# A change to a kernel

A Trainium2 kernel in raw Bass. Each change is traced through the code before it is run; then its result is given, and at the end why.

## The inputs

From the reference program:

~~~python
kernel_name = 'mk_adj_preln_d2_adj_r2_c40eba'
_drawn_inputs = setup_inputs
def setup_inputs(seed: int=0):
    np.random.seed(seed)
    _w = jnp.asarray
    def _rec_inputs():
        import jax
        import jax.numpy as jnp
        _gk = jax.random.key(seed)
        x = -0.0002037 + 1 * jax.random.normal(jax.random.fold_in(_gk, 1), (5000, 128), jnp.float32)
        _a = jax.random.bernoulli(jax.random.fold_in(_gk, 2), 0.0032, (5000, 5000))
        _af = _a.astype(jnp.float32)
        adj = _af
        return (x, adj)
    x, adj = _rec_inputs()
    def _L0_gnn_setup():
        import jax, jax.numpy as jnp
        import numpy as np
        N = 5000
        F = 128
        C = 16
        AL = 0.1
        EPS = 1e-12
        key = jax.random.key(seed)
        k1, k2, k3, k4 = jax.random.split(key, 4)
        A = (jax.random.uniform(k1, (N, N)) > 0.99).astype(jnp.float32)
        x = jax.random.normal(k2, (N, F), dtype=jnp.float32)
        h0 = jax.random.normal(k3, (N, F), dtype=jnp.float32)
        labels = jax.random.randint(k4, (N,), 0, C)
        y = jax.nn.one_hot(labels, C, dtype=jnp.float32)
        return {'input': x, 'A': A, 'h0': h0, 'y': y}
    _L0_gnn_all = _L0_gnn_setup()
    _L0_gnn_in = {k: v for k, v in _L0_gnn_all.items() if k in ('h0', 'y')}
    del _L0_gnn_all
    def _L1_gnn_setup():
        import jax, jax.numpy as jnp
        import numpy as np
        N = 4096
        D = 128
        ALPHA = 0.2
        NEG_INF = -9000000000000000.0
        key = jax.random.key(seed)
        k1, k2, k3, k4, k5, k6 = jax.random.split(key, 6)
        inputs = jax.random.normal(k1, (N, D), dtype=jnp.float32)
        adj = (jax.random.uniform(k2, (N, N)) < 32.0 / N).astype(jnp.float32)
        adj = jnp.maximum(adj, jnp.eye(N, dtype=jnp.float32))
        cmt_weight = jax.random.uniform(k3, (N, 1), dtype=jnp.float32)
        W = jax.random.normal(k4, (D, D), dtype=jnp.float32) * (1.0 / np.sqrt(D))
        a1 = jax.random.normal(k5, (D, 1), dtype=jnp.float32) * 0.1
        a2 = jax.random.normal(k6, (D, 1), dtype=jnp.float32) * 0.1
        return {'inputs': inputs, 'adj': adj, 'cmt_weight': cmt_weight, 'W': W, 'a1': a1, 'a2': a2}
    _L1_gnn_all = _L1_gnn_setup()
    _L1_gnn_in = {k: v for k, v in _L1_gnn_all.items() if k in ('cmt_weight', 'W', 'a1', 'a2')}
    del _L1_gnn_all
    return {'x': x, 'adj': adj, 'L0_gnn_h0': _L0_gnn_in['h0'], 'L0_gnn_y': _L0_gnn_in['y'], 'L1_gnn_cmt_weight': _L1_gnn_in['cmt_weight'], 'L1_gnn_W': _L1_gnn_in['W'], 'L1_gnn_a1': _L1_gnn_in['a1'], 'L1_gnn_a2': _L1_gnn_in['a2']}
def setup_inputs(seed=0):
    import zlib
    import numpy as np
    out = dict(_drawn_inputs(seed))
    spreads = {}
    factors = {'L1_gnn_a1': 3.676}
    for name, (base, spread) in spreads.items():
        noise = np.random.default_rng([zlib.crc32(name.encode()), seed]).standard_normal(out[name].shape)
        drawn = base * np.exp(spread * noise) if base else spread * noise
        out[name] = jnp.asarray(drawn.astype(out[name].dtype))
    for name, factor in factors.items():
        out[name] = (out[name] * factor).astype(out[name].dtype)
    return out
~~~

## The kernel

This version passes the check below. Parts that the changes do not touch are left out, as marked.

~~~python
from contextlib import ExitStack
import concourse.bass as bass
from concourse import mybir
ALU = mybir.AluOpType
ACT = mybir.ActivationFunctionType
F32 = mybir.dt.float32
F16 = mybir.dt.float16
BF16 = mybir.dt.bfloat16
U8 = mybir.dt.uint8
AX = mybir.AxisListType
RMAX = bass.bass_isa.ReduceOp.max
P = 128
N = 5000
F = 128
C = 16
GROUPS = 10
GR = N // GROUPS
T = 4
ST = (GR - P) // (T - 1)
DUP = P - ST
NT = GROUPS * T
GW = T * P
HALF = GROUPS // 2
SLOTS = 5
EPS = 1e-5
L1_EPS = 1e-12
H_SCALE = 1024.0
B_SCALE = 16384.0
SLOPE = 0.2
MIX = 0.9
PAIRS = NT // 2
FIRST = 2 * T
EARLY = NT - T
EARLY_PAIRS = 2
TAIL = (range(0, T - 1), range(T - 1, T))
NEG_ACT = (5,9,13)
F1 = F + 1
TW = 2 * F1 + 1
HT_STEPS, WH_STEPS = (26, 28), (30, 32)
def graph_layers(nc, x, adj, h0, y, w, a1, a2, out, spill, f1_dram):
    with ExitStack() as ctx:
        def sb(name, shape, dt=F32):
            return ctx.enter_context(nc.sbuf_tensor(name, shape, dt))
        def sem(name):
            return ctx.enter_context(nc.semaphore(name))
# ... lines 46 to 60 left out
        def at(lo, n, dt=F32):
            v = arena[:, lo:lo + n]
            return v if dt == F32 else v.bitcast(dt)
        hm = at(0, NT * TW, F16).rearrange("p (k c) -> p k c", k=NT)
        wh = at(0, NT * TW).rearrange("p (k c) -> p k c", k=NT)[:, :, F1:TW]
        xm = hm[:, :, 0:4 * F1].rearrange("p k (m h c) -> p k m h c", m=2, h=2)
        yt = at(10360, 2560, F16)
        abuf = at(12920, 5000, BF16).rearrange("p (s t c) -> p s t c", s=SLOTS, t=T)
        gbuf = at(17920, 1024, F16).rearrange("p (s c) -> p s c", s=4)
        za = at(18944, 1024).rearrange("p (s t c) -> p s t c", s=2, t=T)
        zb = za[:, 0]
        hT = at(19968, 512)
        h0buf = za[:, 1]
        early = mask[:, HALF - 1].rearrange("p k c -> p (k c)")[:, 0:4 * 1000].bitcast(F32)
        ystage = early[:, 0:NT * C].rearrange("p (k c) -> p k c", k=NT)
        wraw, wT, araw = early[:, 640:768], early[:, 768:896], early[:, 896:898]
        stats = stage[:, 0:NT * 6].rearrange("p (k c) -> p k c", k=NT)
        f1b = at(10360, HALF * GW)
        vbuf = at(12920, 2048, BF16).rearrange("p (s j c) -> p s j c", s=4, j=2)
        mpos = at(14968, 2048, BF16).rearrange("p (s j c) -> p s j c", s=4, j=2)
        mneg = at(17016, 2048, BF16).rearrange("p (s j c) -> p s j c", s=4, j=2)
        raw = [v.rearrange("p (t h c) -> p t h c", t=T, h=2)
               for v in (stage[:, :], at(19064, T * 2 * F1))]
        hsb = at(19064, P)
        f1t = [at(12408 + P * i, P) for i in range(2)]
        bcol, dcol, bwc, dwc, sc, ac, cc = (at(20096 + NT * i, NT) for i in range(7))
        mw = at(20416, P)
        pm, gm, sm, hs1 = at(20550, 2), at(20554, 2), at(20558, 8), at(20568, 1)
        f12 = at(20620, 2 * NT)
        f1c, f2c = f12[:, 0:NT], f12[:, NT:2 * NT]
        hsum, top, nf2 = at(20700, 3 * GROUPS), at(20730, 2 * GROUPS), at(20750, NT)
        sums_a = stage[:, 0:T * (F + F1)].rearrange("p (t c) -> p t c", t=T)
        num = raw[0][:, :, 0, :]
        zs = stage[:, :].rearrange("p (t m c) -> p t m c", t=T, m=2)
        ps = ctx.enter_context(nc.psum_tensor("ps", [P, 8, 512], F32))
        bT = [ps[:, b, :].bitcast(BF16)[:, 0:GW] for b in (0, 1)]
        bP = ps[:, 1, :]
        bY = [ps[:, b, :] for b in (2, 3)]
        acc_a = ps[:, 4:8, 0:F + F1]
        acc_b = ps[:, :, 0:2 * F1].rearrange("p (t m) c -> p t m c", m=2)
        x_in = [sem(f"x_in{g}") for g in range(GROUPS)]
        y_in, w_in = sem("y_in"), sem("w_in")
        const_set, ident_set, identb_set = sem("const_set"), sem("ident_set"), sem("identb_set")
        dve_step, pool_step = sem("dve_step"), sem("pool_step")
        yt_raw, yt_set = sem("yt_raw"), sem("yt_set")
        wT_raw, wT_set, wa_raw, wx_set = sem("wT_raw"), sem("wT_set"), sem("wa_raw"), sem("wx_set")
        stats_set, var_set, std_set = sem("stats_set"), sem("var_set"), sem("std_set")
        za_set, za_split, h_set = sem("za_set"), sem("za_split"), sem("h_set")
        h0_in, h0_added = sem("h0_in"), sem("h0_added")
        adj_in = [sem(f"adj_in{i}") for i in range(SLOTS)]
        blk_t, blk_y = sem("blk_t"), sem("blk_y")
        mask_set, g_set = sem("mask_set"), sem("g_set")
        group_done, staged_a, summed_a = sem("group_done"), sem("staged_a"), sem("summed_a")
        x1_set, spilled = sem("x1_set"), sem("spilled")
        var1_set, std1_set, zb_set = sem("var1_set"), sem("std1_set"), sem("zb_set")
        ht_raw, ht_set, wh_raw, wh_out = sem("ht_raw"), sem("ht_set"), sem("wh_raw"), sem("wh_out")
        hs_set, f1t_raw, f1t_set, f1_out, f1_in = (
            sem("hs_set"), sem("f1t_raw"), sem("f1t_set"), sem("f1_out"), sem("f1_in"))
        hsb_set, mean_raw, mw_set = sem("hsb_set"), sem("mean_raw"), sem("mw_set")
        pm_set, gm_set, sm_set, bd_set = sem("pm_set"), sem("gm_set"), sem("sm_set"), sem("bd_set")
        row_set, ac_set, bw_set = sem("row_set"), sem("ac_set"), sem("bw_set")
        zx_set, zx_hi, xm_set = sem("zx_set"), sem("zx_hi"), sem("xm_set")
        neg_step = sem("neg_step")
        reloaded, v_set = sem("reloaded"), sem("v_set")
        mp_set, mn_set, m_used = sem("mp_set"), sem("mn_set"), sem("m_used")
        tile_done, evac, fin = sem("tile_done"), sem("evac"), sem("fin")
        none_set, mean_in, rec_b = sem("none_set"), sem("mean_in"), sem("rec_b")
        relu_set, stage_free = sem("relu_set"), sem("stage_free")
        prep, top_set = sem("prep"), sem("top_set")
        out_ready, out_done = sem("out_ready"), sem("out_done")
        dve_turn, f12_set = sem("dve_turn"), sem("f12_set")
        def rows(src, row0, width, col0=0, ncols=None):
            v = src[bass.ds(row0, GR), :] if not isinstance(row0, int) else src[row0:row0 + GR, :]
            return bass.AP(tensor=v.tensor, offset=v.offset + col0,
                           ap=[[width, P], [ST * width, T], [1, ncols or width]])
        def of_turn(q):
            return (q + HALF) % GROUPS
        def dsn(i, n):
            return slice(i, i + n) if isinstance(i, int) else bass.ds(i, n)
        def one(v, i):
            return v[:, dsn(i, 1)].rearrange("p k c -> p (k c)")
        block = ctx.enter_context(nc.Block())
        @block.sync
        def _(sp):
            def load_f1(q):
                flat = f1_dram[of_turn(q) * T:(of_turn(q) + 1) * T, :]
                sp.dma_start(f1b[:, q % HALF * GW:(q % HALF + 1) * GW],
                             bass.AP(tensor=flat.tensor, offset=flat.offset, ap=[[0, P], [1, GW]])
                             ).then_inc(f1_in, 16)
            for g in range(GROUPS):
                sp.dma_start(xs[:, g * T:(g + 1) * T, :], rows(x, g * GR, F)).then_inc(x_in[g], 16)
            for g in range(GROUPS):
                if g:
                    sp.wait_ge(h0_added, g)
                else:
                    sp.wait_ge(h_set, GROUPS)
                sp.dma_start(h0buf, rows(h0, g * GR, F)).then_inc(h0_in, 16)
                if g < HALF:
                    sp.wait_ge(mask_set, (g + 1) * NT)
# ... lines 160 to 167 left out
                    sp.wait_ge(f1_in, q * 16)
                load_f1(q)
            sp.wait_ge(f1t_set, 2)
            sp.dma_start(f1_dram[EARLY:NT, :], f1t[1][0:NT - EARLY, :]).then_inc(f1_out, 16)
            sp.wait_ge(f1_out, 32)
            sp.wait_ge(f1_in, (HALF - 1) * 16)
            load_f1(HALF - 1)
            for q in range(GROUPS):
                if q < HALF:
                    sp.wait_ge(v_set, (q + 1) * PAIRS)
                    sp.dma_start(mask[:, q].rearrange("p k c -> p (k c)"), spill[q]).then_inc(reloaded, 16)
                    sp.wait_ge(f1_in, (q + HALF) * 16)
                    load_f1(q + HALF)
                    sp.wait_ge(reloaded, (q + 1) * 16)
                if q == HALF - 1:
                    done = range(HALF)
                elif q >= HALF:
                    done = (q,)
                else:
                    done = ()
                for d in done:
                    sp.wait_ge(out_ready, d + (len(TAIL) if d == GROUPS - 1 else 1))
                    g = (d + HALF) % GROUPS
                    o = out[g * GR:(g + 1) * GR, :]
                    sp.dma_start(bass.AP(tensor=o.tensor, offset=o.offset,
                                         ap=[[F, ST], [ST * F, T], [1, F]]),
                                 xs[0:ST, g * T:(g + 1) * T, :]).then_inc(out_done, 16)
                    sp.dma_start(out[g * GR + T * ST:(g + 1) * GR, :], xs[ST:P, g * T + T - 1, :]
                                 ).then_inc(out_done, 16)
            sp.wait_ge(out_done, 16 * 2 * GROUPS)
        @block.gpsimd
        def _(pool):
            nc.gpsimd.memset(ident[:], 0.0).then_inc(pool_step, 1)
            nc.gpsimd.memset(identb[:], 0.0).then_inc(pool_step, 1)
            nc.gpsimd.memset(const[:, 0:1], EPS).then_inc(const_set, 1)
            nc.gpsimd.memset(const[:, 1:2], -2.0).then_inc(const_set, 1)
            pool.wait_ge(pool_step, 2)
            for i, done in ((ident, ident_set), (identb, identb_set)):
                nc.gpsimd.affine_select(out=i[:], in_=i[:], compare_op=ALU.not_equal, fill=1.0,
                                        base=0, pattern=[[-1, P]], channel_multiplier=1).then_inc(done, 1)
            nc.gpsimd.memset(const[:, 3:4], 1.0).then_inc(const_set, 1)
            pool.wait_ge(x_in[4], 16)
            def load(g, i):
                pool.dma_start(abuf[:, i % SLOTS], rows(adj, g * GR, N, i * GR, GR)
                               ).then_inc(adj_in[i % SLOTS], 16)
            def add_parts(p):
                pool.wait_ge(staged_a, p * 2 + 2)
                nc.gpsimd.tensor_tensor(sums_a[:, :, 0:F], sums_a[:, :, 0:F], sums_a[:, :, F1:F + F1],
                                        ALU.add).then_inc(summed_a, 1)
            def low_h(c):
                pool.wait_ge(za_split, 2 * c + 2)
                hg = hm[:, c * T:(c + 1) * T]
                nc.gpsimd.tensor_tensor(hg[:, :, F1:F + F1], za[:, c % 2], hg[:, :, 0:F], ALU.subtract
                                        ).then_inc(h_set, 1)
            for i in range(SLOTS):
                load(0, i)
            low_h(0)
            for i in range(GROUPS):
                if i + 1 < GROUPS:
                    low_h(i + 1)
                pool.wait_ge(blk_t, (i + 1) * T)
                load(0 if i + SLOTS < GROUPS else 1, (i + SLOTS) % GROUPS)
            add_parts(0)
            with pool.Fori(1, GROUPS - 1) as g:
                for i in range(GROUPS):
                    pool.wait_ge(blk_t, g * NT + (i + 1) * T)
                    load(g if i + SLOTS < GROUPS else g + 1, (i + SLOTS) % GROUPS)
                add_parts(g)
            for i in range(SLOTS):
                pool.wait_ge(blk_t, (GROUPS - 1) * NT + (i + 1) * T)
                load(GROUPS - 1, i + SLOTS)
            add_parts(GROUPS - 1)
            for i in range(2):
                pool.wait_ge(pm_set, i + 1)
                nc.gpsimd.partition_all_reduce(gm[:, i:i + 1], pm[:, i:i + 1], P, RMAX).then_inc(gm_set, 1)
            pool.wait_ge(bw_set, 1)
            for c in range(GROUPS):
                if c:
                    pool.wait_ge(xm_set, c)
                nc.gpsimd.tensor_tensor(
                    zs[:, :, 1, :], wh[:, c * T:(c + 1) * T, 0:F1],
                    dwc[:, c * T:(c + 1) * T].unsqueeze(2).to_broadcast([P, T, F1]), ALU.mult
                    ).then_inc(zx_set, 1)
        @block.tensor
        def _(pe):
            pe.wait_ge(ident_set, 1)
            pe.wait_ge(y_in, 16 * T)
            for g in range(GROUPS):
                if g >= 2:
                    pe.wait_ge(yt_set, g - 1)
                for t in range(T):
                    last = nc.tensor.transpose(ps[0:C, g % 2, t * P:(t + 1) * P],
                                               ystage[:, g * T + t, :], ident[:])
                last.then_inc(yt_raw, 1)
            pe.wait_ge(w_in, 48)
            nc.tensor.transpose(ps[:, 4, 0:F], wraw, ident[:]).then_inc(wT_raw, 1)
            pe.wait_ge(wT_set, 1)
            nc.tensor.matmul(ps[:, 5, 0:2], wT, araw, start=True, stop=True).then_inc(wa_raw, 1)
            def fill(g, k, lead=False):
                i = k // T
                if k % T == 0:
                    pe.wait_ge(adj_in[i % SLOTS], g * (16 * GROUPS // SLOTS) + 16 * (i // SLOTS + 1))
                if not lead:
                    pe.wait_ge(mask_set, g * NT + (k - 1))
                for t in range(T):
                    c = ST * (k % T)
                    last = nc.tensor.transpose(bT[k % 2][:, t * P:(t + 1) * P],
                                               abuf[:, i % SLOTS, t, c:c + P], identb[:])
                last.then_inc(blk_t, 1)
            def labels(g, k):
                nc.tensor.matmul(bY[k % 2], yt[0:C, k * P:(k + 1) * P], yt[0:C, dsn(g * GW, GW)],
                                 start=True, stop=True).then_inc(blk_y, 1)
            def add(g, k, first):
                if first and k % T == 0:
                    pe.wait_ge(h_set, k // T + 1)
                pe.wait_ge(g_set, g * NT + (k + 1))
                for t in range(T):
                    if k == 0 and not first and t % 2 == 0:
                        pe.wait_ge(staged_a, g * 2 + (t // 2 - 1))
                    last = nc.tensor.matmul(acc_a[:, t, :], gbuf[:, k % 4, t * P:(t + 1) * P],
                                            hm[:, k, 0:F + F1], start=(k == 0), stop=(k == NT - 1))
                    if k == NT - 1 and t % 2:
                        last.then_inc(group_done, 1)
            def transpose_h(p, part, bank=bP):
                pe.wait_ge(zb_set, p + 1)
                for t in (2 * part, 2 * part + 1):
                    last = nc.tensor.transpose(bank[:, t * P:(t + 1) * P], zb[:, t, :], ident[:])
                last.then_inc(ht_raw, 1)
            def project(p, part, bank=bP):
                pe.wait_ge(ht_set, p * 2 + (part + 1))
                for i in range(2):
                    t = 2 * part + i
                    last = nc.tensor.matmul(bank[:, i * (F + 2):(i + 1) * (F + 2)], hT[:, t * P:(t + 1) * P],
                                            wx[:], start=True, stop=True)
                last.then_inc(wh_raw, 1)
            def group_a(g, first=False, final=False):
                for k in range(NT):
                    ahead = (g if k + 2 < NT else g + 1, (k + 2) % NT)
                    going = not (final and k + 2 >= NT)
                    if not first:
                        if k - 1 in HT_STEPS:
                            pe.wait_ge(ht_set, g * 2 + (HT_STEPS.index(k - 1) - 1))
                        if k - 1 in WH_STEPS:
                            pe.wait_ge(wh_out, g * 2 + (WH_STEPS.index(k - 1) - 1))
                    if going:
                        fill(*ahead)
                    if not first and k in (*HT_STEPS, *WH_STEPS):
                        pe.wait_ge(mask_set, g * NT + (k + 2))
                        if k in HT_STEPS:
                            transpose_h(g - 1, HT_STEPS.index(k))
                        else:
                            project(g - 1, WH_STEPS.index(k))
                    if k == 0 and not first:
                        pe.wait_ge(g_set, g * NT + (k + 1))
                        labels(*ahead)
                    add(g, k, first)
                    if going and (k or first):
                        labels(*ahead)
            pe.wait_ge(identb_set, 1)
            pe.wait_ge(yt_set, GROUPS)
            for k in range(2):
                fill(0, k, True)
                labels(0, k)
            group_a(0, first=True)
            with pe.Fori(1, GROUPS - 1) as g:
                group_a(g)
            group_a(GROUPS - 1, final=True)
            pe.wait_ge(f12_set, 1)
            nc.tensor.transpose(ps[0:EARLY, 2, 0:P], f12[:, 0:EARLY], ident[:]).then_inc(f1t_raw, 1)
            pe.wait_ge(mask_set, GROUPS * NT)
            transpose_h(GROUPS - 1, 0)
            transpose_h(GROUPS - 1, 1, ps[:, 0, :])
            pe.wait_ge(f1t_set, 1)
            for part in range(2):
                project(GROUPS - 1, part, bY[part])
            pe.wait_ge(f12_set, 2)
            nc.tensor.transpose(ps[0:NT - EARLY, 0, 0:P], f1c[:, EARLY:NT], ident[:]).then_inc(f1t_raw, 1)
            pe.wait_ge(f1t_set, 2)
            pe.wait_ge(staged_a, GROUPS * 2)
            def mean_wh():
                pe.wait_ge(hsb_set, 1)
                nc.tensor.matmul(ps[:, 2, 0:F], hsb, wx[:, 0:F], start=True, stop=True).then_inc(mean_raw, 1)
                pe.wait_ge(mw_set, 1)
            mean_wh()
            def turn(q, first=False):
                for p in range(PAIRS):
                    if first and p % 2 == 0:
                        pe.wait_ge(xm_set, p // 2 + 1)
                    pe.wait_ge(mp_set, q * PAIRS + (p + 1))
                    pe.wait_ge(mn_set, q * PAIRS + (p + 1))
                    for t in range(T):
                        if p == 0 and not first:
                            pe.wait_ge(evac, q * T + (t + 1 - T))
                        for j in range(2):
                            k = 2 * p + j
                            for m, src in enumerate((mpos, mneg)):
                                last = nc.tensor.matmul(
                                    acc_b[:, t, m, :], src[:, p % 4, j, t * P:(t + 1) * P],
                                    xm[:, k, m].rearrange("p h c -> p (h c)"),
                                    start=(k == 0), stop=(k == NT - 1))
                        if p == PAIRS - 1:
                            last.then_inc(tile_done, 1)
                    if p < PAIRS - 1:
                        last.then_inc(m_used, 1)
                    else:
                        pe.wait_ge(tile_done, q * T + T)
                        pe.sem_inc(m_used, 1)
            turn(0, first=True)
            with pe.Fori(1, GROUPS) as q:
                turn(q)
        @block.scalar
        def _(act):
            for t in range(T):
                act.dma_start(ystage.rearrange("p (g t) c -> p g t c", t=T)[:, :, t, :],
                              bass.AP(tensor=y.tensor, offset=y.offset + t * ST * C,
                                      ap=[[C, P], [GR * C, GROUPS], [1, C]])).then_inc(y_in, 16)
            act.dma_start(wraw, w).then_inc(w_in, 16)
            act.dma_start(araw[:, 0:1], a1).then_inc(w_in, 16)
            act.dma_start(araw[:, 1:2], a2).then_inc(w_in, 16)
            def deviation_0(i, lo, hi):
                act.wait_ge(var_set, i + 1)
                nc.scalar.activation(inv[:, lo:hi], mv[:, lo:hi, 1], ACT.Sqrt, bias=const[:, 0:1]
                                     ).then_inc(std_set, 1)
            act.wait_ge(const_set, 3)
            deviation_0(0, 0, FIRST)
            for g in range(GROUPS):
                act.wait_ge(yt_raw, g + 1)
                nc.scalar.copy(yt[0:C, g * GW:(g + 1) * GW], ps[0:C, g % 2, :]).then_inc(yt_set, 1)
            act.wait_ge(wT_raw, 1)
            nc.scalar.copy(wT, ps[:, 4, 0:F]).then_inc(wT_set, 1)
            act.wait_ge(wa_raw, 1)
            nc.scalar.copy(wx[:, F:F + 2], ps[:, 5, 0:2]).then_inc(wx_set, 1)
            nc.scalar.copy(wx[:, 0:F], wraw).then_inc(wx_set, 1)
            def high_h(c):
                act.wait_ge(za_set, c + 1)
                nc.scalar.activation(hm[:, c * T:(c + 1) * T, 0:F], za[:, c % 2], ACT.Relu, scale=H_SCALE
                                     ).then_inc(za_split, 1)
            def full_h(c):
                nc.scalar.activation(za[:, c % 2], za[:, c % 2], ACT.Relu, scale=H_SCALE
                                     ).then_inc(za_split, 1)
            def stage_a(p):
                for b in range(2):
                    act.wait_ge(group_done, p * 2 + (b + 1))
                    nc.scalar.copy(sums_a[:, 2 * b:2 * b + 2, :], acc_a[:, 2 * b:2 * b + 2, :]
                                   ).then_inc(staged_a, 1)
            def deviation(p):
                act.wait_ge(var1_set, p + 1)
                nc.scalar.activation(inv[:, dsn(p * T, T)], mv[:, dsn(p * T, T), 1], ACT.Sqrt,
                                     bias=const[:, 0:1]).then_inc(std1_set, 1)
            def relu_h(p, part, bank=bP):
                act.wait_ge(ht_raw, p * 2 + (part + 1))
                c = slice(2 * part * P, 2 * (part + 1) * P)
                nc.scalar.activation(hT[:, c], bank[:, c], ACT.Relu).then_inc(ht_set, 1)
            def collect(p, part, bank=bP):
                act.wait_ge(wh_raw, p * 2 + (part + 1))
                nc.scalar.copy(wh[:, dsn(p * T + 2 * part, 2), :],
                               bank[:, 0:2 * (F + 2)].rearrange("p (t c) -> p t c", t=2)
                               ).then_inc(wh_out, 1)
            def group_a(g, first=False, over=False):
                for k in range(NT):
                    if k == 0 and over:
                        act.wait_ge(spilled, g * 16 - 16 * (HALF - 1))
                    if not first and k - 2 in HT_STEPS:
                        relu_h(g - 1, HT_STEPS.index(k - 2))
                    act.wait_ge(blk_t, g * NT + (k + 1))
                    nc.scalar.activation(mask[:, dsn(g % HALF, 1), k, :].rearrange("p s c -> p (s c)"),
                                         bT[k % 2], ACT.Copy, scale=2.0).then_inc(mask_set, 1)
                    if first and k % T < 2 and k // T + 1 < GROUPS:
                        (high_h, full_h)[k % T](k // T + 1)
                    if not first:
                        if k == 1:
                            stage_a(g - 1)
                        if k == 15:
                            deviation(g - 1)
                        if k - 2 in WH_STEPS:
                            collect(g - 1, WH_STEPS.index(k - 2))
            high_h(0)
            full_h(0)
            deviation_0(1, FIRST, NT)
            group_a(0, first=True)
            with act.Fori(1, HALF) as g:
                group_a(g)
            with act.Fori(HALF, GROUPS) as g:
                group_a(g, over=True)
            stage_a(GROUPS - 1)
            act.wait_ge(f1t_raw, 1)
            nc.scalar.copy(f1t[0][0:EARLY, :], ps[0:EARLY, 2, 0:P]).then_inc(f1t_set, 1)
            deviation(GROUPS - 1)
            nc.scalar.activation(const[:, 2:3], const[:, 0:1], ACT.Exp)
            for part, bank in enumerate((bP, ps[:, 0, :])):
                relu_h(GROUPS - 1, part, bank)
            for part in range(2):
                collect(GROUPS - 1, part, bY[part])
            def hi_features(c):
                if c:
                    act.wait_ge(xm_set, c)
                for t in range(T):
                    k = c * T + t
                    last = nc.scalar.activation(zs[:, t, 0, :], wh[:, k, 0:F1], ACT.Copy,
                                                scale=bwc[:, k:k + 1])
                last.then_inc(zx_set, 1)
                act.wait_ge(zx_set, 2 * c + 2)
                nc.scalar.copy(xm[:, c * T:(c + 1) * T, :, 0, :], zs).then_inc(zx_hi, 1)
            def positive(q, p, first):
                act.wait_ge(v_set, q * PAIRS + (p + 1))
# ... lines 473 to 485 left out
            def evacuate(q):
                act.wait_ge(stage_free, q + 1)
                g4 = of_turn(q) * T
                for t in range(T):
                    act.wait_ge(tile_done, q * T + (t + 1))
                    for m, factor in enumerate((ac, cc)):
                        last = nc.scalar.activation(raw[m][:, t].rearrange("p h c -> p (h c)"),
                                                    acc_b[:, t, m, :], ACT.Copy,
                                                    scale=factor[:, dsn(g4 + t, 1)])
                    last.then_inc(evac, 1)
            def edgeless(q, part=0, tiles=range(T)):
                act.wait_ge(none_set, q + 1 + part)
                for t in tiles:
                    last = nc.scalar.activation(raw[1][:, t, 0, 0:F], mw, ACT.Copy,
                                                scale=den[:, 0, t:t + 1])
                last.then_inc(mean_in, 1)
            def divide(q, part=0, tiles=range(T)):
                act.wait_ge(rec_b, q + 1 + part)
                for t in tiles:
                    last = nc.scalar.activation(num[:, t, 0:F], num[:, t, 0:F], ACT.Relu, scale=rec[:, t:t + 1])
                last.then_inc(relu_set, 1)
# ... lines 507 to 529 left out
            act.wait_ge(f1t_raw, 2)
            nc.scalar.copy(f1t[1][0:NT - EARLY, :], ps[0:NT - EARLY, 0, 0:P]).then_inc(f1t_set, 1)
            for p in range(1, EARLY_PAIRS):
                positive(0, p, True)
# ... lines 534 to 537 left out
                turn(q)
            evacuate(GROUPS - 1)
            for i, tiles in enumerate(TAIL):
                edgeless(GROUPS - 1, i, tiles)
                divide(GROUPS - 1, i, tiles)
        @block.vector
        def _(dve):
            step = [0]
            def chain(ins):
                step[0] += 1
                ins.then_inc(dve_step, 1)
                dve.wait_ge(dve_step, step[0])
            chain(nc.vector.memset(hm[:, :, F:F1], 1.0))
            nc.vector.memset(hm[0:DUP].rearrange("p (g t) c -> p g t c", t=T)[:, :, 1:T, F], 0.0)
            def statistics(g):
                if g < GROUPS:
                    dve.wait_ge(x_in[g], 16)
                    for k in range(g * T, g * T + T):
                        last = nc.vector.bn_stats(stats[:, k, :], xs[:, k, :])
                    last.then_inc(stats_set, 1)
            def aggregate(g):
                dve.wait_ge(stats_set, g + 1)
                for k in range(g * T, g * T + T):
                    last = nc.vector.bn_aggr(mv[:, k, :], stats[:, k, :])
                if g in (FIRST // T - 1, GROUPS - 1):
                    last.then_inc(var_set, 1)
            def newton(lo, n):
                i, t, v = inv[:, lo:lo + n], tmp[:, 0:n], mv[:, lo:lo + n, 1]
                chain(nc.vector.reciprocal(t, i))
                chain(nc.vector.scalar_tensor_tensor(t, v, EPS, t, ALU.add, ALU.mult))
                chain(nc.vector.tensor_tensor(t, t, i, ALU.add))
                chain(nc.vector.tensor_scalar(t, t, 0.5, None, ALU.mult))
                chain(nc.vector.reciprocal(i, t))
                chain(nc.vector.memset(i[0:DUP].rearrange("p (g t) -> p g t", t=T)[:, :, 1:T], 0.0))
            def normalise(dst, g, tiles=range(T)):
                for t in tiles:
                    k = g * T + t
                    last = nc.vector.tensor_scalar(dst[:, t, :], one(xs, k), mv[:, dsn(k, 1), 0],
                                                   inv[:, dsn(k, 1)], ALU.subtract, ALU.mult)
                return last
            def rows_0(c, tiles=range(T)):
                if c >= 2 and 0 in tiles:
                    dve.wait_ge(h_set, c - 1)
                last = normalise(za[:, c % 2], c, tiles)
                if T - 1 in tiles:
                    last.then_inc(za_set, 1)
            def recip(p):
                dve.wait_ge(staged_a, p * 2 + 2)
                nc.vector.tensor_scalar(rec[:], sums_a[:, :, F], L1_EPS, H_SCALE / MIX, ALU.max, ALU.mult
                                        ).then_inc(prep, 1)
            def recip2(p):
                dve.wait_ge(prep, p * PREP + 1)
                nc.vector.reciprocal(rec[:], rec[:]).then_inc(prep, 1)
            def add_h0(p, half):
                dve.wait_ge(h0_in, p * 16 + 16)
                xg = xs[:, dsn(p * T + 2 * half, 2), :].rearrange("p t c -> p (t c)")
                last = nc.vector.scalar_tensor_tensor(
                    xg, h0buf[:, 2 * half:2 * half + 2].rearrange("p t c -> p (t c)"), 1.0 - MIX, xg,
                    ALU.mult, ALU.add)
                if half:
                    last.then_inc(h0_added, 1)
            def update(p, t):
                if t == 0:
                    dve.wait_ge(h0_added, p + 1)
                    dve.wait_ge(prep, p * PREP + 2)
                    dve.wait_ge(summed_a, p + 1)
                xk = one(xs, p * T + t)
                nc.vector.scalar_tensor_tensor(xk, sums_a[:, t, 0:F], rec[:, t:t + 1], xk,
                                               ALU.mult, ALU.add).then_inc(x1_set, 1)
            def moments(p, t):
                dve.wait_ge(x1_set, p * T + (t + 1))
                dve.sem_inc(dve_turn, 1)
                nc.vector.bn_stats(stats1[:, t, :], one(xs, p * T + t)).then_inc(prep, 1)
            def gather(p):
                dve.wait_ge(prep, p * PREP + 6)
                dve.sem_inc(dve_turn, 1)
                for t in range(T):
                    last = nc.vector.bn_aggr(mv1[:, t, :], stats1[:, t, :])
                last.then_inc(prep, 1)
            def keep(p):
                dve.wait_ge(prep, p * PREP + 7)
                nc.vector.tensor_copy(mv[:, dsn(p * T, T), :], mv1[:, :, :]).then_inc(var1_set, 1)
            def newton_step(p, i):
                if i == 0:
                    dve.wait_ge(std1_set, p + 1)
                else:
                    dve.wait_ge(prep, p * PREP + (7 + i))
                dve.sem_inc(dve_turn, 1)
                for n, make in enumerate(NEWTON):
                    if n == i:
                        make(inv[:, dsn(p * T, T)], tmp[:, 0:T], mv[:, dsn(p * T, T), 1]).then_inc(prep, 1)
            NEWTON = (
                lambda i, t, v: nc.vector.reciprocal(t, i),
                lambda i, t, v: nc.vector.scalar_tensor_tensor(t, v, EPS, t, ALU.add, ALU.mult),
                lambda i, t, v: nc.vector.tensor_tensor(t, t, i, ALU.add),
                lambda i, t, v: nc.vector.tensor_scalar(t, t, 0.5, None, ALU.mult),
                lambda i, t, v: nc.vector.reciprocal(i, t),
            )
            PREP = 12
            def rows_h(p, t):
                if t == 0:
                    dve.wait_ge(prep, p * PREP + PREP)
                last = normalise(zb, p, (t,))
                if t == T - 1:
                    last.then_inc(zb_set, 1)
            def sum_h(p, part):
                dve.wait_ge(ht_set, p * 2 + (part + 1))
                hv = hT.rearrange("p (t c) -> p t c", t=T)
                last = nc.vector.tensor_reduce(hsum[:, dsn(p * 3 + part, 1)],
                                               hv[:, 2 * part:2 * part + 2, DUP:P], AX.XY, ALU.add)
                if part:
                    last = nc.vector.tensor_reduce(hsum[:, dsn(p * 3 + 2, 1)], hv[:, 0, 0:DUP], AX.X,
                                                   ALU.add)
                last.then_inc(hs_set, 1)
            def largest(p, part):
                dve.wait_ge(wh_out, p * 2 + (part + 1))
                nc.vector.tensor_reduce(top[:, dsn(p * 2 + part, 1)], wh[:, dsn(p * T + 2 * part, 2), 0:F],
                                        AX.XY, ALU.max, apply_absolute_value=True).then_inc(top_set, 1)
            PARTS = {
                0: lambda p: add_h0(p, 0), 1: lambda p: add_h0(p, 1), 3: lambda p: recip(p), 4: lambda p: recip2(p),
                5: lambda p: update(p, 0), 6: lambda p: update(p, 1),
                7: lambda p: update(p, 2), 8: lambda p: update(p, 3),
                9: lambda p: moments(p, 0), 10: lambda p: moments(p, 1),
                11: lambda p: moments(p, 2), 12: lambda p: moments(p, 3),
                13: lambda p: gather(p), 14: lambda p: keep(p),
                17: lambda p: newton_step(p, 0), 18: lambda p: newton_step(p, 1),
                19: lambda p: newton_step(p, 2), 20: lambda p: newton_step(p, 3),
                21: lambda p: newton_step(p, 4), 22: lambda p: rows_h(p, 0), 23: lambda p: rows_h(p, 1),
                24: lambda p: rows_h(p, 2), 25: lambda p: rows_h(p, 3),
                HT_STEPS[0] + 3: lambda p: sum_h(p, 0), HT_STEPS[1] + 3: lambda p: sum_h(p, 1),
                WH_STEPS[0] + 3: lambda p: largest(p, 0), WH_STEPS[1] + 3: lambda p: largest(p, 1),
            }
            def group_a(g, first=False):
                for k in range(NT):
                    dve.wait_ge(mask_set, g * NT + (k + 1))
                    dve.wait_ge(blk_y, g * NT + (k + 1))
                    m = mask[:, dsn(g % HALF, 1), k, :].rearrange("p s c -> p (s c)")
                    nc.vector.scalar_tensor_tensor(gbuf[:, k % 4, :], m, 0.5, bY[k % 2],
                                                   ALU.mult, ALU.mult).then_inc(g_set, 1)
                    if first and k // T + 2 < GROUPS:
                        rows_0(k // T + 2, (k % T,))
                    if not first and k in PARTS:
                        PARTS[k](g - 1)
            for g in range(FIRST // T + 1):
                statistics(g)
                if g:
                    aggregate(g - 1)
            for g in range(FIRST // T + 1, FIRST // T + 3):
                statistics(g)
                aggregate(g - 1)
            dve.wait_ge(std_set, 1)
            newton(0, FIRST)
            rows_0(0)
            rows_0(1)
            for g in range(FIRST // T + 3, GROUPS + 1):
                statistics(g)
                aggregate(g - 1)
            dve.wait_ge(std_set, 2)
            newton(FIRST, NT - FIRST)
            group_a(0, first=True)
            with dve.Fori(1, GROUPS) as g:
                group_a(g)
            def compare(q, p, first):
                if p >= 4 or not first:
                    dve.wait_ge(mp_set, q * PAIRS + (p - 3))
                    dve.wait_ge(mn_set, q * PAIRS + (p - 3))
                for j in range(2):
                    k = 2 * p + j
                    m = mask[:, dsn(q % HALF, 1), k, :].rearrange("p s c -> p (s c)")
                    last = nc.vector.scalar_tensor_tensor(
                        vbuf[:, p % 4, j, :], f1b[:, dsn(q % HALF * GW, GW)], nf2[:, k:k + 1], m,
                        ALU.is_gt, ALU.add)
                last.then_inc(v_set, 1)
            def negative(q, p, first):
                dve.wait_ge(v_set, q * PAIRS + (p + 1))
                if p in NEG_ACT and not first:
                    dve.wait_ge(mn_set, q * PAIRS + p)
                    dve.sem_inc(mn_set, 1)
                    return
                if p >= 4 or not first:
                    dve.wait_ge(m_used, q * PAIRS + (p - 3))
                nc.vector.tensor_scalar(mneg[:, p % 4], vbuf[:, p % 4], 2.0, None, ALU.is_equal
                                        ).then_inc(mn_set, 1)
            def columns(lo, hi):
                nc.vector.tensor_copy(f12.rearrange("p (c k) -> p c k", c=2)[:, :, lo:hi],
                                      wh[:, lo:hi, F:F + 2].rearrange("p k c -> p c k")
                                      ).then_inc(f12_set, 1)
                chain(nc.vector.tensor_scalar(nf2[:, lo:hi], wh[:, lo:hi, F + 1], -1.0, None, ALU.mult))
# ... lines 726 to 764 left out
            def low_features(c):
                dve.wait_ge(zx_hi, c + 1)
                xg = xm[:, c * T:(c + 1) * T]
                nc.vector.tensor_tensor(xg[:, :, :, 1, :], zs, xg[:, :, :, 0, :], ALU.subtract
                                        ).then_inc(xm_set, 1)
            FIN = 5
            def add_sums(q):
                dve.wait_ge(evac, q * T + T)
                nc.vector.tensor_tensor(raw[0], raw[0], raw[1], ALU.add).then_inc(fin, 1)
            def add_low(q):
                dve.wait_ge(fin, q * FIN + 1)
                nc.vector.tensor_tensor(num, num, raw[0][:, :, 1, :], ALU.add).then_inc(fin, 1)
            def edgeless(q):
                dve.wait_ge(fin, q * FIN + 2)
                nc.vector.tensor_scalar(den[:, 0, :], num[:, :, F], 0.0, None, ALU.is_equal
                                        ).then_inc(none_set, 1)
            def whole(q):
                dve.wait_ge(none_set, q + 1)
                nc.vector.tensor_tensor(den[:, 1, :], num[:, :, F], den[:, 0, :], ALU.add
                                        ).then_inc(fin, 1)
            def invert(q):
                dve.wait_ge(fin, q * FIN + 3)
                nc.vector.reciprocal(den[:, 1, :], den[:, 1, :]).then_inc(fin, 1)
            def scale_rec(q):
                dve.wait_ge(fin, q * FIN + 4)
                nc.vector.tensor_scalar(rec[:], den[:, 1, :], sm[:, 2:3], None, ALU.mult).then_inc(fin, 1)
            def add_mean(q):
                dve.wait_ge(mean_in, q + 1)
                dve.wait_ge(fin, q * FIN + 5)
                nc.vector.tensor_tensor(num[:, :, 0:F], num[:, :, 0:F], raw[1][:, :, 0, 0:F], ALU.add
                                        ).then_inc(rec_b, 1)
            def result(q):
                dve.wait_ge(relu_set, q + 1)
                xg = xs[:, dsn(of_turn(q) * T, T), :]
                nc.vector.tensor_tensor(xg, xg, num[:, :, 0:F], ALU.add).then_inc(out_ready, 1)
            def free_stage(q):
                dve.wait_ge(out_ready, q + 1)
                dve.sem_inc(stage_free, 1)
            RESULT = {
                5: lambda q: add_sums(q), 6: lambda q: add_low(q), 7: lambda q: edgeless(q),
                8: lambda q: whole(q), 9: lambda q: invert(q), 10: lambda q: scale_rec(q),
                14: lambda q: add_mean(q), 18: lambda q: result(q), 19: lambda q: free_stage(q),
            }
            def turn(q, first=False, back=False):
# ... lines 809 to 849 left out
_INS = ["x", "adj", "L0_gnn_h0", "L0_gnn_y", "L1_gnn_W", "L1_gnn_a1", "L1_gnn_a2"]
def kernel(**inputs):
# ... lines 852 to 856 left out
    for name in _INS:
        a = _np.ascontiguousarray(inputs[name])
        arrays[f"in_{name}_dram"] = a
        args.append(nc.dram_tensor(f"in_{name}_dram", a.shape, mybir.dt.from_np(a.dtype),
                                   kind="ExternalInput").ap())
    out = nc.dram_tensor("out_0_dram", (N, F), F32, kind="ExternalOutput").ap()
    spill = nc.dram_tensor("mask_spill", (HALF, P, NT * GW), U8, kind="Internal").ap()
    f1_dram = nc.dram_tensor("f1_row", (NT, P), F32, kind="Internal").ap()
# ... lines 865 to 868 left out
~~~

## The check

Each version is built for the chip and then run in the instruction-level simulator with its race detector on. The run must end, and the outputs must be finite and agree with the reference within bounds. A version can fail by a data race, a semaphore race, a deadlock, NaN or inf, wrong values, a read of memory that it has not written, or a refusal by the build. The simulator fills memory that was never written with NaN and refuses most reads of bytes that still belong to an earlier tile.

## Change 1, to the kernel above

~~~diff
--- before.py
+++ after.py
@@ -110,7 +110,8 @@
         adj_in = [sem(f"adj_in{i}") for i in range(SLOTS)]
         blk_t, blk_y = sem("blk_t"), sem("blk_y")
         mask_set, g_set = sem("mask_set"), sem("g_set")
-        group_done, staged_a, summed_a = sem("group_done"), sem("staged_a"), sem("summed_a")
+        group_done, summed_a = sem("group_done"), sem("summed_a")
+        staged_a, staged_v = sem("staged_a"), sem("staged_v")
         x1_set, spilled = sem("x1_set"), sem("spilled")
         var1_set, std1_set, zb_set = sem("var1_set"), sem("std1_set"), sem("zb_set")
         ht_raw, ht_set, wh_raw, wh_out = sem("ht_raw"), sem("ht_set"), sem("wh_raw"), sem("wh_out")
@@ -211,7 +212,8 @@
                 pool.dma_start(abuf[:, i % SLOTS], rows(adj, g * GR, N, i * GR, GR)
                                ).then_inc(adj_in[i % SLOTS], 16)
             def add_parts(p):
-                pool.wait_ge(staged_a, p * 2 + 2)
+                pool.wait_ge(staged_a, p + 1)
+                pool.wait_ge(staged_v, p + 1)
                 nc.gpsimd.tensor_tensor(sums_a[:, :, 0:F], sums_a[:, :, 0:F], sums_a[:, :, F1:F + F1],
                                         ALU.add).then_inc(summed_a, 1)
             def low_h(c):
@@ -283,7 +285,7 @@
                 pe.wait_ge(g_set, g * NT + (k + 1))
                 for t in range(T):
                     if k == 0 and not first and t % 2 == 0:
-                        pe.wait_ge(staged_a, g * 2 + (t // 2 - 1))
+                        pe.wait_ge(staged_v if t else staged_a, g)
                     last = nc.tensor.matmul(acc_a[:, t, :], gbuf[:, k % 4, t * P:(t + 1) * P],
                                             hm[:, k, 0:F + F1], start=(k == 0), stop=(k == NT - 1))
                     if k == NT - 1 and t % 2:
@@ -406,10 +408,8 @@
                 nc.scalar.activation(za[:, c % 2], za[:, c % 2], ACT.Relu, scale=H_SCALE
                                      ).then_inc(za_split, 1)
             def stage_a(p):
-                for b in range(2):
-                    act.wait_ge(group_done, p * 2 + (b + 1))
-                    nc.scalar.copy(sums_a[:, 2 * b:2 * b + 2, :], acc_a[:, 2 * b:2 * b + 2, :]
-                                   ).then_inc(staged_a, 1)
+                act.wait_ge(group_done, p * 2 + 1)
+                nc.scalar.copy(sums_a[:, 0:2, :], acc_a[:, 0:2, :]).then_inc(staged_a, 1)
             def deviation(p):
                 act.wait_ge(var1_set, p + 1)
                 nc.scalar.activation(inv[:, dsn(p * T, T)], mv[:, dsn(p * T, T), 1], ACT.Sqrt,
@@ -581,8 +581,12 @@
                 last = normalise(za[:, c % 2], c, tiles)
                 if T - 1 in tiles:
                     last.then_inc(za_set, 1)
+            def stage_v(p):
+                dve.wait_ge(group_done, p * 2 + 2)
+                nc.vector.tensor_copy(sums_a[:, 2:4, :], acc_a[:, 2:4, :]).then_inc(staged_v, 1)
             def recip(p):
-                dve.wait_ge(staged_a, p * 2 + 2)
+                dve.wait_ge(staged_a, p + 1)
+                dve.wait_ge(staged_v, p + 1)
                 nc.vector.tensor_scalar(rec[:], sums_a[:, :, F], L1_EPS, H_SCALE / MIX, ALU.max, ALU.mult
                                         ).then_inc(prep, 1)
             def recip2(p):
@@ -654,7 +658,7 @@
                 nc.vector.tensor_reduce(top[:, dsn(p * 2 + part, 1)], wh[:, dsn(p * T + 2 * part, 2), 0:F],
                                         AX.XY, ALU.max, apply_absolute_value=True).then_inc(top_set, 1)
             PARTS = {
-                0: lambda p: add_h0(p, 0), 1: lambda p: add_h0(p, 1), 3: lambda p: recip(p), 4: lambda p: recip2(p),
+                0: lambda p: stage_v(p), 1: lambda p: add_h0(p, 0), 2: lambda p: add_h0(p, 1), 3: lambda p: recip(p), 4: lambda p: recip2(p),
                 5: lambda p: update(p, 0), 6: lambda p: update(p, 1),
                 7: lambda p: update(p, 2), 8: lambda p: update(p, 3),
                 9: lambda p: moments(p, 0), 10: lambda p: moments(p, 1),
~~~

### Trace

1. The hunks in order.
   - Semaphores: `staged_a` stays and `staged_v` is new.
   - GpSimd `add_parts`: the wait `staged_a >= 2p+2` becomes `staged_a >= p+1` and `staged_v >= p+1`. Buffer `sums_a`.
   - PE `add`, k=0: t=0 waits `staged_a >= g`, t=2 waits `staged_v >= g`. PSUM banks 4 to 7.
   - ACT `stage_a`: copies only `acc_a[:, 0:2]` (banks 4, 5), with one increment.
   - DVE: new `stage_v` copies `acc_a[:, 2:4]` (banks 6, 7) into `sums_a[:, 2:4]`. `recip` waits for both semaphores.
   - `PARTS`: key 0 is `stage_v`, and `add_h0` moves to keys 1 and 2.

2. Semaphore budget. The change adds one name to a list under a hundred. The Trainium skill ("The Big Picture") gives 256 per core. This closes.

3. `add_parts(p)`. For p=0 it waits `staged_a >= 1` and `staged_v >= 1`; for p=9 it waits for 10 and 10. It reads and writes all four tiles of `sums_a`. Tiles 0 and 1 come from ACT's single increment, tiles 2 and 3 from DVE's. Both halves are ordered before the add.

4. PE `add`, k=0.
   - g=1: t=0 waits `staged_a >= 1`, which is `stage_a(0)` complete, so banks 4 and 5 have been read. t=2 waits `staged_v >= 1`, so banks 6 and 7 have been read.
   - g=5 waits for 5 and 5; g=9 waits for 9 and 9.
   - Each group contributes one increment, so the thresholds match. PE never writes a bank still being evacuated.
   - While DVE reads banks 6 and 7, ACT reads 4 and 5. The Trainium skill ("PSUM") says that different banks run clean, so no bank collision arises here.

5. Can the new DVE part form a cycle at k=0?
   - DVE in group g waits `mask_set >= 40g+1` and `blk_y >= 40g+1`. Fill and labels for (g, 0) are issued by PE in group g-1 at k=38 through `ahead`, so they do not need `staged_v`.
   - DVE then increments `g_set` to 40g+1 and `stage_v(g-1)` waits `group_done >= 2(g-1)+2 = 2g`.
   - PE gives `group_done` at k=39 of group g-1, for t=1 and t=3, so the count reaches 2g. Those matmuls wait for `g_set >= 40g`, already issued by DVE.
   - PE at (g, 0) waits `g_set >= 40g+1`, then `staged_a >= g`. ACT's `stage_a(g-1)` at k=1 needs `blk_t >= 40g+2`, and fill (g, 1) was issued at k=39.
   - No cycle appears in the steady state.

6. Operands of `stage_v`. `nc.vector.tensor_copy` has one PSUM input in fp32 and an SBUF output in fp32, both [128, 2, 257]. VectorE may read PSUM. The operand is legal.

7. Does the new write to `sums_a[:, 2:4]` race with older readers?
   - Its columns in `stage` are 514 to 1027. `stats` uses `stage[:, 0:240]`, so it does not overlap.
   - `update(p-1, 2)` and `update(p-1, 3)` read those tiles on DVE. `moments` for t=2 and t=3 waits `x1_set >= 4(p-1)+3` and `+4` on the same queue, before the next group, so the reads are complete.
   - GpSimd's `add_parts(p-1)` is complete because `update(p-1, 0)` waited `summed_a >= p`.
   - `recip(p-1)` read column F; `recip2` waited on its `prep`. This closes.

8. `recip(p)` sits at key 3, after `stage_v` at key 0. It waits `staged_v >= p+1`, a real completion wait for the same-engine read, and `staged_a >= p+1` for ACT's half. For p=0 these are 1 and 1. ACT reaches `stage_a(0)` at k=1 of group 1, without needing a DVE part.

9. `add_h0` at keys 1 and 2. It waits `h0_in >= 16p+16`; the second half increments `h0_added` to p+1. `update(p, 0)` at key 5 waits `h0_added >= p+1`, which stands later in the queue. SP's next load waits `h0_added >= g`, so `h0buf` is not overwritten early. `prep` still gets 12 increments per group: recip, recip2, four moments, gather and five newton steps. `stage_v` adds none, so `PREP = 12` holds.

10. Are there readers of `staged_a` that the diff leaves alone? After the last group, PE has `pe.wait_ge(f1t_set, 2)` followed by `pe.wait_ge(staged_a, GROUPS * 2)`, a threshold of 20. No hunk touches that line.

11. The increments of `staged_a`. Before the change `stage_a` looped over b in range(2), so 10 calls gave 20. Now the only printed increment is `.then_inc(staged_a, 1)` in the single copy.
    - ACT calls `stage_a(g - 1)` at k=1 for g=1 to 4 in the first `Fori` and for g=5 to 9 in the second. That is 9 calls, for p=0 to 8.
    - `stage_a(GROUPS - 1)` adds the tenth.
    - The final value is 10, and DVE's ten increments go to `staged_v`. Could something else supply the other ten? The omitted ACT and DVE ranges are unchanged, and the original count of 20 was met exactly by the printed copies. The threshold 20 is out of reach.

12. What hangs behind this wait. PE does not reach `mean_wh()`, so `mean_raw` is never incremented, nor does it reach `turn(0, first=True)`, so `tile_done` stays at 0. ACT's `evacuate` waits `tile_done >= 1` and never passes. `out_ready` is never given by `result`, and SP's waits on `out_ready` and `out_done >= 16 * 2 * GROUPS` stand for ever. The run cannot end.

13. The last group's DVE parts lie in omitted lines (726 to 764), so whether `stage_v(9)` is dispatched there, and in which order with `add_h0`, cannot be settled. If it is missing, `add_parts(9)` and `recip(9)` also wait for ever. This leads to the same class and does not soften step 11.

14. Weighing. In the group loop the split evacuation is ordered in both directions by steps 4, 5 and 7, so no race or wrong value is expected before the end of layer 0. The certain fault on every schedule is `pe.wait_ge(staged_a, GROUPS * 2)`, needing 20 when only 10 arrive. The forecast is a hang with PE stopped before `mean_wh`.

Verdict before the run: it deadlocks (chance of passing: 2 in 100).

### Result

The version deadlocked.

~~~text
DeadlockException: Deadlock detected!
simulate(): machine quiescent with 34 timeline(s) still parked — deadlock:
  core 0 I-113: parked on SemWait { wait: SyncWait { sync_type: semaphore, id: 173, ant_name: Some("v_set"), wait_mode: sem_ge_imm, wait_value: Some(20), wait_reg: None }, receive_overhead_ns: 0 }
  core 0 I-1983: parked on SemWait { wait: SyncWait { sync_type: semaphore, id: 142, ant_name: Some("staged_a"), wait_mode: sem_ge_imm, wait_value: Some(20), wait_reg: None }, receive_overhead_ns: 12 }
  core 0 I-351: parked on SemWait { wait: SyncWait { sync_type: semaphore, id: 170, ant_name: Some("xm_set"), wait_mode: sem_ge_imm, wait_value: Some(1), wait_reg: None }, receive_overhead_ns: 35 }
  core 0 I-3577: parked on SemWait { wait: SyncWait { sync_type: semaphore, id: 170, ant_name: Some("xm_set"), wait_mode: sem_ge_imm, wait_value: Some(1), wait_reg: None }, receive_overhead_ns: 8 }
[cut]
~~~

## Trying a fix

Steps 10 and 11 found it: I-1983, parked on `staged_a` at 20, is `pe.wait_ge(staged_a, GROUPS * 2)`, with ten increments available. The repair demands ten from `staged_a` and ten from `staged_v`, covering both evacuated halves before PSUM reuse. The message is cut.

~~~diff
--- before.py
+++ after.py
@@ -346,5 +346,6 @@
             nc.tensor.transpose(ps[0:NT - EARLY, 0, 0:P], f1c[:, EARLY:NT], ident[:]).then_inc(f1t_raw, 1)
             pe.wait_ge(f1t_set, 2)
-            pe.wait_ge(staged_a, GROUPS * 2)
+            pe.wait_ge(staged_a, GROUPS)
+            pe.wait_ge(staged_v, GROUPS)
             def mean_wh():
                 pe.wait_ge(hsb_set, 1)
~~~

Both counts reach 10. PE had passed `f1t_set` at 2, behind `transpose_h(GROUPS - 1, 0)` and its `zb_set` of 10. That needs `prep` at 120, so `recip(GROUPS - 1)` and the `staged_v` increment before it ran. This settles step 13. The remaining risk is another old threshold or ordering fault in left-out lines, or one in layer 1 that the hang hid. Those lines passed unchanged before, so passing is likely. Chance of passing: 91 in 100.

The patched version passed the check.

The pass confirms that both totals of 10 are reached and that layer 1 then ends within bounds; the patched version was not run on a chip. The patch cures the fault, gives up no part of the change, and adds no order beyond the two evacuated halves. The forecast's "This settles step 13" holds for the dispatch of `stage_v(9)`, but its order against `add_h0` stays unknown, in left-out lines.

## Why change 1 failed

The rule comes from the code: a `wait_ge` passes only if its increments reach the value. Before the change, the two copies of `stage_a` in each of ten calls met the final threshold exactly, and held PE back from banks 4 to 7 until they were read. A chip would be harmed too: an unsatisfiable semaphore wait is a kernel hang in the Trainium skill ("Debugging Trainium Hangs").

The trace in hindsight. Steps 10 and 11 decided it, and they hold. Step 12 names `evacuate` as the point behind the stall; the message shows waits parked earlier, on `xm_set` at 1, one of them likely ACT in `hi_features`. Step 12 also has SP standing at `out_ready` and `out_done`; the message shows `v_set` at 20, SP's q=0 threshold, so it never reaches those waits. Step 13 rested on left-out lines. The pass settles the dispatch, since PE in the patched version waits for `staged_v` at 10; the first message already implied it, because PE stood beyond waits that need `recip(9)`. The order against `add_h0` remains unseen. The orderings of steps 3 to 9 are consistent with the pass.

To carry over. When a change splits one engine's increments over two semaphores, list every wait on the old name, including those after the loops, and recompute each threshold against the new total.
